# A change to a kernel

A Trainium2 kernel in raw Bass. Each change is traced through the code before it is run; then its result is given, and at the end why.

## The inputs

The reference program's inputs, by name, type and shape:

~~~text
x: float32 [1250, 512]
src: int32 [41250]
dst: int32 [41250]
edge_attr_512: float32 [41250, 512]
L0_gnn_virt_h: float32 [1, 512]
L0_gnn_virt_edge_index: int32 [2, 1]
L0_gnn_Wq: float32 [512, 512]
L0_gnn_Wk: float32 [512, 512]
L0_gnn_Wv: float32 [512, 512]
L0_gnn_bn_gamma: float32 [512]
L0_gnn_bn_beta: float32 [512]
L0_mix_w_qkv: float32 [512, 1536]
L0_mix_w_out: float32 [512, 512]
L0_mix_b_out: float32 [512]
L0_ffn_gate_w: float32 [8, 512]
L0_ffn_w1: float32 [8, 512, 128]
L0_ffn_b1: float32 [8, 128]
L0_ffn_w2: float32 [8, 128, 512]
L0_ffn_b2: float32 [8, 512]
L0_ffn_sw1: float32 [512, 512]
L0_ffn_sb1: float32 [512]
L0_ffn_sw2: float32 [512, 512]
L0_ffn_sb2: float32 [512]
L1_gnn_Wm: float32 [512, 512]
L1_gnn_bm: float32 [512]
L1_gnn_Wu: float32 [512, 1024]
L1_gnn_bu: float32 [512]
L1_gnn_gamma: float32 [512]
L1_gnn_beta: float32 [512]
L1_mix_qkv_w: float32 [1536, 512]
L1_mix_qkv_b: float32 [1536]
L1_mix_out_w: float32 [512, 512]
L1_mix_out_b: float32 [512]
L1_mix_ln_gamma: float32 [512]
L1_mix_ln_beta: float32 [512]
L1_ffn_attn_w: float32 [512, 1]
L1_ffn_attn_b: float32 [1]
L1_ffn_gate_w: float32 [512, 8]
L1_ffn_gate_b: float32 [8]
L1_ffn_w1: float32 [8, 512, 256]
L1_ffn_b1: float32 [8, 256]
L1_ffn_w2: float32 [8, 256, 512]
L1_ffn_b2: float32 [8, 512]
~~~

## The kernel

This version passes the check below. Parts that the changes do not touch are left out, as marked.

~~~python
import concourse.bass as bass
from concourse import mybir
from contextlib import ExitStack
import numpy as np
F32 = mybir.dt.float32
F32R = mybir.dt.float32r
BF16 = mybir.dt.bfloat16
FP16 = mybir.dt.float16
I32 = mybir.dt.int32
U32 = mybir.dt.uint32
U16 = mybir.dt.uint16
ALU = mybir.AluOpType
ACT = mybir.ActivationFunctionType
AX = mybir.AxisListType
ds = bass.ds
N = 1250
D = 512
E = 41250
H = 8
DH = D // H
P = 125
NT = N // P
NP = NT // 2
KT = D // 128
EC = 128
GC = 6
# ... lines 27 to 33 stand in the diff
        self.nc, self.ctx = nc, ctx
        self.banks = ctx.enter_context(nc.psum_tensor("banks", [128, 8, 512], F32))
        self.sems = []
    def sem(self, name):
        self.sems.append(self.nc.alloc_semaphore(name=name))
        return self.sems[-1]
    def clear(self):
        self.nc.clear_and_free_semaphores(self.sems)
        self.nc.all_engine_barrier()
# ... lines 43 to 284 stand in the diff
        for dram, hi, lo in pieces:
            rows = min(max(1, STAGE // hi.shape[-1]), hi.shape[1])
            self.pieces += [((dram, r, rows), hi[:, r:r + rows], lo[:, r:r + rows])
                            for r in range(0, hi.shape[1], rows)] if len(hi.shape) == 3 else [((dram, 0, 0), hi, lo)]
        self.stage = sb(f"{name}_stage", [128, stages, STAGE], F32)
        self.s_in = [k.sem(f"s_{name}_w_in{b}") for b in range(stages)]
        self.s_hi = k.sem(f"s_{name}_w_hi")
        self.s_lo = k.sem(f"s_{name}_w_lo")
    def view(self, n):
        hi = self.pieces[n][1]
        rows, size = hi.shape[0], hi.free_size()
        flat = self.stage[:rows, n % self.stages, 0:size]
        return flat if len(hi.shape) == 2 else flat.rearrange("p (a b) -> p a b", b=hi.shape[-1])
    def load(self, sp, *chosen, first=0, last=None):
        for n, ((dram, r, rows), _, _) in list(enumerate(self.pieces))[first:last]:
            if n >= self.stages:
                sp.wait_ge(self.s_lo, n - self.stages + 1)
# ... lines 302 to 306 left out
    def high(self, act):
        for n, (_, hi, _) in enumerate(self.pieces):
            act.wait_ge(self.s_in[n % self.stages], 16 * (n // self.stages + 1))
            act.copy(hi, self.view(n)).then_inc(self.s_hi, 1)
    def low(self, dve):
        for n, (_, hi, lo) in enumerate(self.pieces):
            dve.wait_ge(self.s_hi, n + 1)
            dve.tensor_tensor(lo, self.view(n), hi.bitcast(F32), ALU.subtract).then_inc(self.s_lo, 1)
    def split(self, pool):
        for n, (_, hi, lo) in enumerate(self.pieces):
            pool.wait_ge(self.s_in[n % self.stages], 16 * (n // self.stages + 1))
            pool.tensor_copy(hi, self.view(n)).then_inc(self.s_hi, 1)
            pool.wait_ge(self.s_hi, n + 1)
            pool.tensor_tensor(lo, self.view(n), hi.bitcast(F32), ALU.subtract).then_inc(self.s_lo, 1)
    def wait(self, pe, pieces=None):
        pe.wait_ge(self.s_lo, pieces or len(self.pieces))
def product(pe, out, lhs, rhs, at, terms, first=True, last=True):
    n = 0
    for term in terms:
        for a, b in ((0, 0), (0, 1), (1, 0)):
            l, r = at(lhs[a], rhs[b], term)
            n += 1
            ins = pe.matmul(out, l, r, start=first and n == 1, stop=last and n == 3 * len(terms))
    return ins
class Normed:
    def __init__(self, k, sb, name, x, mean, rstd, ident, bank, affine=None):
        self.k, self.x, self.mean, self.rstd, self.ident, self.bank = k, x, mean, rstd, ident, bank
        self.affine = affine
        self.xn = sb(f"{name}_xn", [P, 2, D], F32)
        self.hi = sb(f"{name}_hi", [128, KT, 2, P], F32R)
        self.lo = sb(f"{name}_lo", [128, KT, 2, P], F32R)
# ... lines 338 to 340 left out
        self.s_hi = k.sem(f"s_{name}_hi")
        self.s_lo = k.sem(f"s_{name}_lo")
# ... lines 343 to 368 left out
    def high(self, act, i, used=None, value=0, step=0, halves=(0, 1)):
        for h in halves:
            act.wait_ge(self.s_xt, 2 * i + h + 1)
            if used is not None:
                act.wait_ge(used, value + step * h)
            act.copy(self.hi[:, :, h, :], self.psum(h)).then_inc(self.s_hi, 1)
    def low(self, dve, i):
        for h in range(2):
            dve.wait_ge(self.s_xt, 2 * i + h + 1)
            dve.wait_ge(self.s_hi, 2 * i + h + 1)
            dve.tensor_tensor(self.lo[:, :, h, :], self.psum(h), self.hi[:, :, h, :].bitcast(F32),
                              ALU.subtract).then_inc(self.s_lo, 1)
    def wait(self, pe, i):
        pe.wait_ge(self.s_lo, 2 * i + 2)
# ... lines 383 to 386 left out
def chain(eng, sem, start=0):
    n = [start]
    def link(ins):
        n[0] += 1
        ins.then_inc(sem, 1)
        eng.wait_ge(sem, n[0])
    return link
class Stats:
    def __init__(self, k, sb, name, x, mean, rstd, again=None):
        self.x, self.mean, self.rstd, self.again = x, mean, rstd, again
        self.stats = sb(f"{name}_stats", [P, NT, k.nc.vector.BN_STATS_DIM], F32)
        self.mv = sb(f"{name}_mv", [P, NT, 2], F32)
        self.var = sb(f"{name}_var", [P, 2, NT], F32)
        self.s_bn = k.sem(f"s_{name}_bn")
# ... lines 401 to 403 left out
    def tile(self, dve, t, landed=None):
        if landed is not None:
            dve.wait_ge(landed, t * 16 + 16)
        dve.bn_stats(flat(self.stats, t), flat(self.x, t)).then_inc(self.s_bn, 1)
# ... lines 408 to 410 left out
    def finish(self, dve):
        mean, rstd, again, mv, var = self.mean, self.rstd, self.again, self.mv, self.var
        dve.wait_ge(self.s_bn, NT)
        for t in range(NT):
            dve.bn_aggr(mv[:, t, :], self.stats[:, t, :]).then_inc(self.s_ag, 1)
        dve.wait_ge(self.s_ag, NT)
        link = chain(dve, self.s_st)
# ... lines 418 to 428 left out
    def root(self, act):
        act.wait_ge(self.s_st, 2)
        act.activation(self.var[:, 1, :], self.var[:, 0, :], ACT.Sqrt).then_inc(self.s_sq, 1)
        if self.again is not None:
            act.wait_ge(self.s_st, 6)
            act.activation(self.var[:, 1, :], self.var[:, 0, :], ACT.Sqrt).then_inc(self.s_sq, 1)
def attention_phase(k, x, y, mean, rstd, counts, counts_d, ident, Wq, Wk, Wv):
    nc = k.nc
    banks = k.banks
    with ExitStack() as ctx:
        def sb(name, shape, dt):
            return ctx.enter_context(nc.sbuf_tensor(name, shape, dt))
# ... lines 441 to 443 left out
        with ExitStack() as inner:
# ... lines 445 to 464 left out
            def _(sp):
                w.load(sp)
                late.load(sp)
                sp.dma_start(counts_d.rearrange("t p a d -> p t a d"), counts[:, :, :, :]).then_inc(s_stc, 16)
                sp.wait_ge(s_stc, 16)
            @block.gpsimd
            def _(pool):
                pool.memset(vs[:, :, :, DH:DH + 1], 1.0).then_inc(s_one, 1)
                late.split(pool)
            @block.tensor
            def _(pe):
                xt.transposes(pe, 0)
                w.wait(pe, len(w.pieces) // 2)
                with pe.Fori(0, NP) as i:
                    xt.wait(pe, i)
                    xt.transposes(pe, i + 1)
                    for a in range(4):
                        pe.wait_ge(s_kl, 4 * i + a + 1)
                        product(pe, banks[:, 2 + a % 2, 0:2 * P], wk, xt.parts(), feature_tile(a),
                                range(KT)).then_inc(s_kp, 1)
                    w.wait(pe)
                    for h in range(2):
                        pe.wait_ge(s_vc, 2 * i + h + 1)
                        ins = product(pe, banks[:P, 4 + h, :], xt.parts(), wv, half_of(h), range(KT))
                        ins.then_inc(s_vp, 1)
# ... lines 490 to 533 left out
        on = sb("on", [P, 2, D // 2], F32)
# ... lines 535 to 548 left out
        block = ctx.enter_context(nc.Block())
# ... lines 550 to 644 left out
        def _(dve):
# ... lines 646 to 655 left out
            def divide(i, q):
                dve.wait_ge(s_ot, H * i + HG * (q + 1))
                out = banks[:P, 0:2, 0:HG * (DH + 1)].rearrange("p g (h d) -> p g h d", d=DH + 1)
                first = 6 * (2 * i + q)
# ... lines 660 to 681 left out
            with dve.Fori(0, NP) as i:
                clip(i, 0)
                for n in range(NU):
# ... lines 685 to 689 left out
                    cnt = counts[:, ds(2 * i, 2), 2 * u:2 * u + 2, :].rearrange("p g j d -> p j g d")
# ... lines 691 to 708 left out
def mix_phase(k, name, x, y, mean, rstd, ident, mask_in, head_cols, head_rows, wqkv, qkv_b, q_cols, wout, out_b, affine=None, base=None,
              norm=None):
    nc, banks = k.nc, k.banks
    with ExitStack() as ctx:
        def sb(nm, shape, dt):
            return ctx.enter_context(nc.sbuf_tensor(f"{name}_{nm}", shape, dt))
        def sem(nm):
            return k.sem(f"s_{name}_{nm}")
# ... lines 717 to 726 left out
        with ExitStack() as inner:
# ... lines 728 to 739 left out
            stats = Stats(k, sbi, f"{name}s", x, base[0], base[1], again=rstd) if base else None
# ... lines 741 to 757 left out
            s_one, s_f, s_w, s_wh = sem("one"), sem("f"), sem("w"), sem("wh")
# ... lines 759 to 792 left out
            def _(pool):
                pool.memset(ones[:, :], 1.0).then_inc(s_one, 1)
                late.split(pool)
                if norm:
                    pool.sem_inc(s_ba, 1)
                    pool.memset(sums_sq[:, :], 0.0).then_inc(s_ba, 1)
                    with pool.Fori(0, NP) as i:
                        for h in range(2):
                            pool.wait_ge(s_ba, 2 * i + h + 2)
                            pool.wait_ge(s_bs, 2 * i + h + 1)
                            pool.tensor_tensor(sums_sq[:, :], sums_sq[:, :], sq[:, h, :], ALU.add).then_inc(s_ba, 1)
            @block.tensor
            def _(pe):
# ... lines 806 to 828 left out
                def sums(i):
                    for h in range(2):
                        pe.wait_ge(s_kl, 2 * i + h + 1)
                        pe.wait_ge(s_vl, 2 * i + h + 3)
                        for j in range(KT):
                            c = slice(128 * j, 128 * (j + 1))
                            for a, b in ((vh, kh), (vh, kl), (vl, kh)):
                                pe.matmul(banks[:, 6, c], a[:, h, c], b[:, h, c], start=False, stop=False,
                                          skip_group_check=True)
# ... lines 838 to 856 left out
            def _(act):
# ... lines 858 to 861 left out
                with act.Fori(0, NP) as i:
                    for h in range(2):
                        if bias:
                            act.wait_ge(s_kb, 2 * i + h + 1)
                            src = kb[:, h, :]
                        else:
                            act.wait_ge(s_kp, 2 * i + h + 1)
                            src = banks[:P, 2 + h, :]
# ... lines 870 to 973 left out
        block = ctx.enter_context(nc.Block())
        def tile(a, t):
            return a[:, ds(t, 1), :].rearrange("p a f -> p (a f)")
# ... lines 977 to 1117 left out
def flat(a, t):
    return a[:, ds(t, 1), :].rearrange("p a f -> p (a f)")
def plain(a, b, c):
    return a[:, c, :], b[:, c, :]
def experts_phase(k, x, mean, rstd, ident, sel, gate_w, w1, sw1, w2, sw2, b1_cols, b2_rows):
    nc, banks = k.nc, k.banks
    EX, FT = 8, 12
    with ExitStack() as ctx:
        def sb(nm, shape, dt):
            return ctx.enter_context(nc.sbuf_tensor(f"moe_{nm}", shape, dt))
        def sem(nm):
            return k.sem(f"s_moe_{nm}")
        v1 = [sb(f"v1{a}", [128, KT, 1024], F32R) for a in range(2)]
# ... lines 1131 to 1145 left out
        stats = Stats(k, sb, "st1", x, mean, rstd)
# ... lines 1147 to 1159 left out
        s_ct = sem("ct")
# ... lines 1161 to 1168 left out
        block = ctx.enter_context(nc.Block())
# ... lines 1170 to 1172 left out
        def _(sp):
            sp.dma_start(b1[:, :], b1_cols).then_inc(s_bl, 16)
            sp.dma_start(hp[0:EX, :, :].rearrange("p a b -> p (a b)"), sel[:, 0:4 * P]).then_inc(s_bl, 16)
            sp.dma_start(hr[0:EX, :, :].rearrange("p a b -> p (a b)"), sel[:, 4 * P:8 * P]).then_inc(s_bl, 16)
            sp.dma_start(g1[0:EX, 0:2, :, :].rearrange("p a b c -> p (a b c)")[:, 0:EX * 128 - 8 * P],
                         sel[:, 8 * P:EX * 128]).then_inc(s_bl, 16)
            w.load(sp)
            late.load(sp)
        @block.gpsimd
        def _(pool):
            pool.iota(iota8[:, :], [[1, EX]], base=0, channel_multiplier=0,
                      allow_small_or_imprecise_dtypes=True).then_inc(s_c0, 1)
            late.split(pool)
# ... lines 1186 to 1273 left out
                def link(ins):
                    n[0] += 1
                    ins.then_inc(s_gs, 1)
                    dve.wait_ge(s_gs, LINKS * i + n[0])
# ... lines 1278 to 1327 left out
def graph_phase(k, x, y, mean, rstd, ident, deg, counts_d, esum_d, wm, wu, bias_rows, gamma, beta):
    nc, banks = k.nc, k.banks
    with ExitStack() as ctx:
        def sb(nm, shape, dt):
            return ctx.enter_context(nc.sbuf_tensor(f"gn_{nm}", shape, dt))
        def sem(nm):
            return k.sem(f"s_gn_{nm}")
# ... lines 1335 to 1348 left out
        at = [sb(f"at{a}", [128, KT, 2, P], F32R) for a in range(2)]
# ... lines 1350 to 1353 left out
        stats = sb("stats", [P, NT, nc.vector.BN_STATS_DIM], F32)
# ... lines 1355 to 1364 left out
        s_at = sem("at")
# ... lines 1366 to 1373 left out
        block = ctx.enter_context(nc.Block())
# ... lines 1375 to 1400 left out
        def _(pool):
            late.split(pool)
            pool.wait_ge(s_row, 32)
            with pool.Fori(0, NT) as t:
                pool.tensor_tensor(flat(y, t), flat(y, t), row[:, 1, :], ALU.add).then_inc(s_yb, 1)
        @block.tensor
        def _(pe):
# ... lines 1408 to 1424 left out
            with pe.Fori(0, NP) as i:
# ... lines 1426 to 1448 left out
                for h in range(2):
                    out = banks[:P, 4 + h, :]
                    product(pe, out, xt.parts(), wus, half_of(h), range(KT), last=False)
                    product(pe, out, mt, wus, lambda a, b, c: (a[:, c, h, :], b[:, KT + c, :]), range(KT), first=False,
                            last=False)
# ... lines 1454 to 1491 left out
        def _(dve):
# ... lines 1493 to 1565 left out
            for t in range(NT):
                dve.bn_aggr(mv[:, t, :], stats[:, t, :]).then_inc(s_bs, 1)
# ... lines 1568 to 1584 left out
def pooled_phase(k, x, mean, rstd, ident, attn_w, attn_b, gate_w, gate_b, w1, b1_cols, w2, b2, out):
    nc, banks = k.nc, k.banks
    EX, HT, TOP = 8, 2, 2
    with ExitStack() as ctx:
        def sb(nm, shape, dt):
            return ctx.enter_context(nc.sbuf_tensor(f"po_{nm}", shape, dt))
        def sem(nm):
            return k.sem(f"s_po_{nm}")
# ... lines 1593 to 1595 left out
        with ExitStack() as inner:
# ... lines 1597 to 1615 left out
            stats = Stats(k, sbi, "st3", x, mean, rstd)
            s_in, s_c, s_x, s_m, s_w, s_s = sem("in"), sem("c"), sem("x"), sem("m"), sem("w"), sem("s")
            s_pa, s_se = sem("pa"), sem("se")
            s_all, s_e, s_pl, s_gl, s_ge, s_gb = sem("all"), sem("e"), sem("pl"), sem("gl"), sem("ge"), sem("gb")
            block = inner.enter_context(nc.Block())
            @block.sync
            def _(sp):
                sp.dma_start(aw[:, :], attn_w.partition_broadcast(P)).then_inc(s_in, 16)
                sp.dma_start(ab[:, :], attn_b.partition_broadcast(P)).then_inc(s_in, 16)
                sp.dma_start(gw[:, :, :], gate_w.rearrange("(c p) e -> p c e", p=128)).then_inc(s_in, 16)
                sp.dma_start(gb[:, :], gate_b.partition_broadcast(1)).then_inc(s_in, 16)
            @block.gpsimd
            def _(pool):
                pool.memset(ones[:, :], 1.0)
                pool.iota(iota8[:, :], [[1, EX]], base=0, channel_multiplier=0,
                          allow_small_or_imprecise_dtypes=True).then_inc(s_c, 1)
                pool.wait_ge(s_in, 64)
                for t in range(NT):
                    pool.wait_ge(s_x, t + 1)
                    if t >= 2:
                        pool.wait_ge(s_w, t - 1)
                    pool.tensor_tensor(xw[:, t % 2, :], xa[:, t, :], aw[:, :], ALU.mult).then_inc(s_m, 1)
                pool.wait_ge(s_s, 4)
                pool.partition_all_reduce(glob[:, :], top[:, 0:1], 128, bass.bass_isa.ReduceOp.max).then_inc(s_all, 1)
            @block.vector
            def _(dve):
# ... lines 1642 to 1644 left out
                for t in range(NT + 2):
                    if t < NT:
                        dve.tensor_scalar(xa[:, t, :], x[:, t, :], mean[:, t:t + 1], rstd[:, t:t + 1], ALU.subtract,
                                          ALU.mult).then_inc(s_x, 1)
                    if t >= 2:
                        dve.wait_ge(s_m, t - 1)
                        dve.tensor_reduce(sc[:, 0, t - 2:t - 1], xw[:, t % 2, :], AX.X, ALU.add).then_inc(s_w, 1)
# ... lines 1652 to 1658 left out
                dve.wait_ge(s_all, 1)
                link(dve.tensor_scalar(top[:, 1:2], glob[:, :], -1.0, None, ALU.mult))
                dve.wait_ge(s_e, 1)
                dve.tensor_reduce(esum[:, :], sc[:, 1, :], AX.X, ALU.add).then_inc(s_se, 1)
# ... lines 1663 to 1679 left out
                for j, seen in ((0, r1[:, 3]), (1, r1[:, 4])):
                    best, least = r0[:, 3 + j:4 + j], r0[:, 5:6]
# ... lines 1682 to 1697 left out
            def _(act):
                stats.root(act)
                act.wait_ge(s_s, 5)
                act.activation(sc[:, 1, :], sc[:, 0, :], ACT.Exp, bias=top[:P, 1:2]).then_inc(s_e, 1)
                act.wait_ge(s_s, 10)
                act.activation(r1[:, 2], r1[:, 1], ACT.Exp).then_inc(s_ge, 1)
            @block.tensor
            def _(pe):
                pe.wait_ge(s_c, 1)
                pe.wait_ge(s_e, 1)
                pe.wait_ge(s_pa, NT)
                for c in range(KT):
                    pe.matmul(banks[:, 0, c:c + 1], acc[:, c * 128:(c + 1) * 128], ones[:, 0:1], start=True, stop=True)
                pe.wait_ge(s_se, 1)
                pe.matmul(banks[:, 1, 0:1], ones[:, :], esum[:, :], start=True, stop=True).then_inc(s_pl, 1)
                pe.wait_ge(s_s, 7)
                for c in range(KT):
                    ins = pe.matmul(banks[0:1, 2, 0:EX], pl[:, c:c + 1], gw[:, c, :], start=c == 0, stop=c == KT - 1)
                ins.then_inc(s_gl, 1)
                pe.wait_ge(s_gb, 1)
                pe.matmul(banks[:P, 3, 0:TOP], ones[0:1, 0:P], gn[:, :], start=True, stop=True).then_inc(s_gb, 1)
        FT = TOP * HT
        v1 = [sb(f"v1{a}", [128, KT, FT * 128], F32R) for a in range(2)]
# ... lines 1721 to 1739 left out
        s_b1, s_one = sem("b1"), sem("one")
# ... lines 1741 to 1747 left out
        block = ctx.enter_context(nc.Block())
        @block.sync
        def _(sp):
            e = [sp.value_load(chosen[0:1, j:j + 1], min_val=0, max_val=EX - 1) for j in range(TOP)]
            for j in range(TOP):
                sp.dma_start(b1[:, j * HT:(j + 1) * HT], b1_cols[ds(e[j], 1)].rearrange("a p f -> (a p) f"))\
                  .then_inc(s_b1, 16)
            w.load(sp, e)
            with sp.Fori(0, NT) as t:
                sp.wait_ge(s_y, TOP * t + TOP + 2)
                sp.dma_start(out[ds(t * P, P), :], flat(x, t)).then_inc(s_out, 16)
            sp.wait_ge(s_out, NT * 16)
# ... lines 1760 to 1782 left out
        def _(act):
# ... lines 1784 to 1787 left out
            with act.Fori(0, NP) as i:
                for f in range(FT):
# ... lines 1790 to 1794 left out
                    act.copy(ht[0][:, f, :, :].rearrange("p h n -> p (h n)"), hf[:, f % 2, :]).then_inc(s_hh, 1)
# ... lines 1796 to 1801 left out
        def _(dve):
# ... lines 1803 to 1808 left out
            with dve.Fori(0, NP) as i:
                xt.rows(dve, i + 1)
                for f in range(FT):
                    dve.wait_ge(s_hh, FT * i + f + 1)
                    dve.tensor_tensor(ht[1][:, f, :, :].rearrange("p h n -> p (h n)"), hf[:, f % 2, :],
                                      ht[0][:, f, :, :].bitcast(F32).rearrange("p h n -> p (h n)"),
                                      ALU.subtract).then_inc(s_hl, 1)
                xt.low(dve, i + 1)
                for n in range(2 * TOP):
# ... lines 1818 to 1822 left out
                    dve.scalar_tensor_tensor(flat(x, t), eo[:, n % 2, :], gcol[:, j:j + 1], flat(x, t), ALU.mult,
                                             ALU.add).then_inc(s_y, 1)
def graph_transformer(nc, x_in, src, dst, edge_attr, ident_in, mask_in, head_cols, head_rows, sel_in, mean_in,
                      wq, wk, wv, bn_gamma, bn_beta, mix0_wqkv, mix0_wout, mix0_bout,
                      f0_gate, f0_w1, f0_sw1, f0_w2, f0_sw2, f0_b1, f0_b2,
                      gn_wm, gn_wu, gn_bias, gn_gamma, gn_beta,
                      mix1_wqkv, mix1_b, mix1_bq, mix1_wout, mix1_bout, mix1_gamma, mix1_beta,
                      f1_attn_w, f1_attn_b, f1_gate_w, f1_gate_b, f1_w1, f1_b1, f1_w2, f1_b2, out):
    counts_d = nc.dram_tensor("edge_counts", [NT, P, NT, P], U16).ap()
    esum_d = nc.dram_tensor("edge_sums", [NT, P, D], F32).ap()
    with ExitStack() as ctx:
        k = Kernel(nc, ctx)
        ident = k.keep("ident", [128, 128], F32)
        mean = k.keep("mean", [P, NT], F32)
# ... lines 1837 to 1843 stand in the diff
            with ExitStack() as inner:
                def sb(name, shape, dt):
# ... lines 1846 to 1857 stand in the diff
                      norm=(mean_in, bn_gamma, bn_beta))
            x, y = y, x
            experts_phase(k, x, mean, rstd, ident, sel_in, f0_gate, f0_w1, f0_sw1, f0_w2, f0_sw2, f0_b1, f0_b2)
            k.clear()
            mix_phase(k, "mix1", x, y, mean, again, ident, mask_in, head_cols, head_rows, mix1_wqkv, mix1_b, mix1_bq, mix1_wout, mix1_bout,
                      affine=(mix1_gamma, mix1_beta), base=(mean, rstd))
            graph_phase(k, x, y, mean, rstd, ident, deg, counts_d, esum_d, gn_wm, gn_wu, gn_bias, gn_gamma, gn_beta)
            pooled_phase(k, y, mean, rstd, ident, f1_attn_w, f1_attn_b, f1_gate_w, f1_gate_b, f1_w1, f1_b1, f1_w2, f1_b2, out)
def lay_out(i):
    def swap(name, *axes):
        return i[name].transpose(*axes) if axes else i[name].T
    def edges(name, pad):
        a = np.pad(i[name], (0, G * GE - E), constant_values=pad)
        return a.reshape(G * GC, EC).T
    bm, bu = i["L1_gnn_bm"], i["L1_gnn_bu"]
    zero = np.zeros_like(bm)
    return {
        "x": i["x"],
        "src": edges("src", 4095),
        "dst": edges("dst", N),
        "edge_attr": np.pad(i["edge_attr_512"], ((0, G * GE - E), (0, 0))),
# ... lines 1879 to 1883 left out
        "mean_of_nodes": np.full((128, 128), 1.0 / N, np.float32),
# ... lines 1885 to 1915 left out
~~~

## The check

Each version is built for the chip and then run in the instruction-level simulator with its race detector on. The run must end, and the outputs must be finite and agree with the reference within bounds. A version can fail by a data race, a semaphore race, a deadlock, NaN or inf, wrong values, a read of memory that it has not written, or a refusal by the build. The simulator fills memory that was never written with NaN and refuses most reads of bytes that still belong to an earlier tile.

## Change 1, to the kernel above

~~~diff
--- before.py
+++ after.py
@@ -27,7 +27,9 @@
 GE = GC * EC
 G = -(-E // GE)
 STAGE = 2 * D
-POOL_LO = (0, 1, 3, 4)
+CH = G * GC
+UP = 3
+WIN = 64
 EPS = 1e-5
 class Kernel:
     def __init__(self, nc, ctx):
@@ -43,242 +45,230 @@
         self.sems = []
     def keep(self, name, shape, dt):
         return self.ctx.enter_context(self.nc.sbuf_tensor(name, shape, dt))
-def edge_phase(k, src, dst, edge_attr, counts, esum_d, deg, ident, x_in, x, stats):
+def edge_phase(k, src, dst, edge_attr, counts, esum_d, deg, ident, ident_in, x_in, x, stats):
     nc = k.nc
     ctx = ExitStack()
     with ctx:
         def sb(name, shape, dt):
             return ctx.enter_context(nc.sbuf_tensor(name, shape, dt))
         SW = 418
-        idx_i = sb("idx_i", [128, 2, G * GC], I32)
-        dst_f = sb("dst_f", [128, G * GC], F32)
-        src_f = sb("src_f", [128, G * GC], F32)
-        gext = sb("gext", [128, 2, G], F32)
-        gall = sb("gall", [128, 2, G], F32)
-        tcol = sb("tcol", [1, 2, NT, G], F32)
-        gnum = sb("gnum", [1, 2, NT, G], F32)
-        tmask = sb("tmask", [1, 3, NT, G], F32)
-        tlim = sb("tlim", [1, 6, NT], F32)
-        tab = sb("tab", [1, 3, NT], I32)
+        NS = 2 * UP
+        CP = CH // 3
+        W2 = 2 * NT
+        SHIFT = 16 * CH
+        wins = ((0, WIN), (WIN, P))
+        idx_i = sb("idx_i", [128, 2, CH], I32)
+        dst_f = sb("dst_f", [128, 2 * CH], F32)
+        src_f = sb("src_f", [128, 2 * CH], F32)
+        cext = sb("cext", [CP, 2, 3], F32)
+        wlim = sb("wlim", [CP, 2, W2, 3], F32)
+        cnum = sb("cnum", [CP, 2, W2, 3], F32)
+        wmask = sb("wmask", [CP, 3, W2, 3], F32)
+        wext = sb("wext", [CP, 2 * W2], F32)
+        wcol = sb("wcol", [2 * W2, 1], F32)
+        span = sb("span", [1, 8, NT, 2], F32)
+        ni = sb("ni", [1, 2, NT], I32)
+        nf = sb("nf", [1, 6, NT], F32)
+        tab = sb("tab", [1, 4, NT], I32)
         iota_s = sb("iota_s", [128, 3 * SW], FP16)
-        iota_t = sb("iota_t", [128, NT, P + 1], FP16)
-        raw = sb("raw", [128, GC, D], F32)
-        e_hi = sb("e_hi", [128, GC, D], F32R)
-        e_lo = sb("e_lo", [128, GC, D], F32R)
-        oh_s = sb("oh_s", [128, GC, 3 * SW], BF16)
-        oh_d = sb("oh_d", [128, GC, P + 1], F32R)
+        raw = sb("raw", [128, NS, D], F32)
+        oh_s = sb("oh_s", [128, NS, 3 * SW], BF16)
+        oh_d = sb("oh_d", [128, NS, WIN], F32)
         oh_db = oh_d[:, :, :].bitcast(BF16).rearrange("p c (n two) -> p c n two", two=2)[:, :, :, 1]
-        zero_b = sb("zero_b", [128, D], BF16)
-        ct = sb("ct", [128, 3 * SW], F32)
-        es = sb("es", [P, D], F32)
-        s_idx = k.sem("s_idx")
+        ct = sb("ct", [P, 3 * SW], F32)
+        es = sb("es", [P, 2, D], F32)
+        s_const = k.sem("s_const")
+        s_dstin = k.sem("s_dstin")
+        s_srcin = k.sem("s_srcin")
         s_iota = k.sem("s_iota")
         s_big = k.sem("s_big")
+        s_dst = k.sem("s_dst")
+        s_rows = k.sem("s_rows")
         s_prep = k.sem("s_prep")
-        s_all = k.sem("s_all")
+        s_wt = k.sem("s_wt")
         s_tab = k.sem("s_tab")
-        s_raw = [k.sem(f"s_raw{c}") for c in range(GC)]
-        s_hi = [k.sem(f"s_hi{c}") for c in range(GC)]
-        s_lo = [k.sem(f"s_lo{c}") for c in range(GC)]
-        s_oh = [k.sem(f"s_oh{c}") for c in range(GC)]
-        s_use = [k.sem(f"s_use{c}") for c in range(GC)]
+        s_raw = [k.sem(f"s_raw{c}") for c in range(NS)]
+        s_oh = [k.sem(f"s_oh{c}") for c in range(NS)]
+        s_use = [k.sem(f"s_use{c}") for c in range(NS)]
         s_fin = k.sem("s_fin")
         s_ct = k.sem("s_ct")
         s_es = k.sem("s_es")
-        s_ste = k.sem("s_ste")
-        s_x = k.sem("s_x")
-        s_xu = k.sem("s_xu")
+        s_ste = [k.sem(f"s_ste{b}") for b in range(2)]
+        s_x = [k.sem(f"s_x{b}") for b in range(2)]
         s_tr = k.sem("s_tr")
         s_tre = k.sem("s_tre")
         banks = k.banks
         block = ctx.enter_context(nc.Block())
         edge_h = edge_attr.rearrange("(c p) f -> c p f", p=EC)
         def visits(eng, t):
-            v0 = eng.value_load(tab[0:1, 0, ds(t, 1)], min_val=0, max_val=NT * G)
-            v1 = eng.value_load(tab[0:1, 1, ds(t, 1)], min_val=1, max_val=NT * G)
+            v0 = eng.value_load(tab[0:1, 0, t:t + 1], min_val=0, max_val=NT * CH)
+            v1 = eng.value_load(tab[0:1, 1, t:t + 1], min_val=1, max_val=NT * CH)
             return v0, v1
+        def first_chunks(eng, t):
+            return [eng.value_load(tab[0:1, 2 + w, t:t + 1], min_val=0, max_val=2 * SHIFT) for w in range(2)]
         @block.sync
         def _(sp):
-            sp.dma_start(idx_i[:, 0, :], src).then_inc(s_idx, 16)
-            sp.dma_start(idx_i[:, 1, :], dst).then_inc(s_idx, 16)
+            sp.dma_start(idx_i[:, 1, :], dst).then_inc(s_dstin, 16)
+            sp.dma_start(idx_i[:, 0, :], src).then_inc(s_srcin, 16)
             sp.wait_ge(s_tab, 1)
-            with sp.Fori(0, NT) as t:
+            for t in range(NT):
                 v0, v1 = visits(sp, t)
-                shift = sp.value_load(tab[0:1, 2, ds(t, 1)], min_val=0, max_val=2 * NT * G)
+                at = first_chunks(sp, t)
                 with sp.Fori(v0, v1) as v:
-                    g = sp.snap(nc.s_assert_within(v + shift - NT * G, 0, G - 1))
-                    for c in range(GC):
-                        sp.wait_ge(s_lo[c], v + 1)
-                        sp.dma_start(raw[:, c, :], edge_h[ds(GC * g + c, 1), :, :].rearrange("a p f -> (a p) f"))\
-                          .then_inc(s_raw[c], 16)
-            sp.wait_ge(s_ste, NT * 16 + 16)
-            sp.wait_ge(s_x, NT * 16 + 16)
+                    for j in range(UP):
+                        for w in range(2):
+                            c = 2 * j + w
+                            n = sp.snap(UP * v + at[w] + (j - SHIFT))
+                            g = sp.snap(nc.s_assert_within(n - (n > CH - 1) * (n - (CH - 1)), 0, CH - 1))
+                            sp.wait_ge(s_use[c], v + 1)
+                            sp.dma_start(raw[:, c, :], edge_h[ds(g, 1), :, :].rearrange("a p f -> (a p) f"))\
+                              .then_inc(s_raw[c], 16)
+            for b in range(2):
+                sp.wait_ge(s_ste[b], NP * 16)
         @block.gpsimd
         def _(pool):
-            pool.iota(tcol[:, 0, :, :], [[P, NT], [0, G]], base=0, channel_multiplier=0,
+            pool.iota(wlim[:, 0, :, :].rearrange("p (t w) c -> p t w c", w=2), [[P, NT], [WIN, 2], [0, 3]], base=0,
+                      channel_multiplier=0, allow_small_or_imprecise_dtypes=True)
+            pool.iota(wlim[:, 1, :, :].rearrange("p (t w) c -> p t w c", w=2), [[P, NT], [P - WIN, 2], [0, 3]],
+                      base=WIN, channel_multiplier=0, allow_small_or_imprecise_dtypes=True)
+            pool.iota(cnum[:, 0, :, :], [[0, W2], [-CP, 3]], base=CH, channel_multiplier=-1,
                       allow_small_or_imprecise_dtypes=True)
-            pool.iota(tcol[:, 1, :, :], [[P, NT], [0, G]], base=P, channel_multiplier=0,
-                      allow_small_or_imprecise_dtypes=True)
-            pool.iota(gnum[:, 0, :, :], [[0, NT], [1, G]], base=1, channel_multiplier=0,
-                      allow_small_or_imprecise_dtypes=True)
-            pool.iota(gnum[:, 1, :, :], [[0, NT], [-1, G]], base=G, channel_multiplier=0,
+            pool.iota(cnum[:, 1, :, :], [[0, W2], [CP, 3]], base=1, channel_multiplier=1,
                       allow_small_or_imprecise_dtypes=True).then_inc(s_iota, 1)
-            pool.wait_ge(s_prep, 5)
-            pool.partition_all_reduce(gall[:, :, :].rearrange("p a g -> p (a g)"),
-                                      gext[:, :, :].rearrange("p a g -> p (a g)"), 128,
-                                      bass.bass_isa.ReduceOp.max).then_inc(s_all, 1)
             pool.iota(iota_s[:, :], [[1, 3 * SW]], base=0, channel_multiplier=0,
-                      allow_small_or_imprecise_dtypes=True)
-            pool.iota(iota_t[:, :, :], [[P, NT], [1, P + 1]], base=0, channel_multiplier=0,
                       allow_small_or_imprecise_dtypes=True).then_inc(s_big, 1)
-            for c in POOL_LO:
-                pool.sem_inc(s_lo[c], 1)
-            pool.wait_ge(s_tab, 1)
-            with pool.Fori(0, NT) as t:
-                v0, v1 = visits(pool, t)
-                with pool.Fori(v0, v1) as v:
-                    for c in POOL_LO:
-                        pool.wait_ge(s_hi[c], v + 1)
-                        pool.wait_ge(s_use[c], v + 1)
-                        pool.tensor_tensor(e_lo[:, c, :], raw[:, c, :], e_hi[:, c, :].bitcast(F32),
-                                           ALU.subtract).then_inc(s_lo[c], 1)
-        @block.scalar
-        def _(act):
-            def rows_of(t):
-                act.dma_start(flat(x, t), x_in[ds(t * P, P), :]).then_inc(s_x, 16)
-            rows_of(0)
-            act.sem_inc(s_es, 1)
-            act.sem_inc(s_ste, 16)
-            act.sem_inc(s_ct, 1)
-            act.wait_ge(s_tab, 1)
-            with act.Fori(0, NT) as t:
-                v0, v1 = visits(act, t)
-                with act.Fori(v0, v1) as v:
-                    for c in range(GC):
-                        act.wait_ge(s_raw[c], v * 16 + 16)
-                        act.wait_ge(s_use[c], v + 1)
-                        act.copy(e_hi[:, c, :], raw[:, c, :]).then_inc(s_hi[c], 1)
-                act.wait_ge(s_fin, t + 1)
-                act.wait_ge(s_tr, t + 1)
-                act.copy(ct[:P, :].rearrange("p (b f) -> p b f", b=3), banks[:P, 0:3, 0:SW]).then_inc(s_ct, 1)
-                act.wait_ge(s_ste, t * 16 + 16)
-                act.copy(es[:, :], banks[:P, 3, :]).then_inc(s_es, 1)
-                act.wait_ge(s_ct, t + 2)
-                act.copy(deg[:, ds(t, 1)], ct[:P, N:N + 1])
-                act.wait_ge(s_xu, t + 1)
-                rows_of(act.snap(nc.s_assert_within((t + 1) % NT, 0, NT - 1)))
-                act.wait_ge(s_es, t + 2)
-                act.dma_start(esum_d[ds(t, 1), :, :].rearrange("t p f -> (t p) f"),
-                              es[:, :]).then_inc(s_ste, 16)
-            stats.root(act)
         @block.vector
         def _(dve):
-            dve.wait_ge(s_idx, 32)
-            dve.tensor_copy(src_f[:, :], idx_i[:, 0, :]).then_inc(s_prep, 1)
-            dve.tensor_copy(dst_f[:, :], idx_i[:, 1, :]).then_inc(s_prep, 1)
-            def counts_out(t):
-                dve.tensor_copy(counts[:, ds(t, 1), 0:8, :].rearrange("p t (b a) f -> p (t b) (a f)", b=2),
-                                banks[:P, 4:6, 0:4 * P])
-                dve.tensor_copy(counts[:, ds(t, 1), 8:NT, :].rearrange("p t a f -> p (t a f)"),
-                                banks[:P, 6, 0:2 * P]).then_inc(s_tre, 1)
-            dve.memset(banks[:, 4:7, :], 0.0)
-            dve.memset(oh_s[:, :, N:], 1.0)
-            dve.memset(zero_b[:, :], 0.0).then_inc(s_prep, 1)
-            dve.wait_ge(s_prep, 3)
-            dg = dst_f[:, :].rearrange("p (g c) -> p g c", c=GC)
-            dve.tensor_reduce(gext[:, 0, :], dg, AX.X, ALU.max).then_inc(s_prep, 1)
-            dve.tensor_reduce(gext[:, 1, :], dg, AX.X, ALU.min, negate=True).then_inc(s_prep, 1)
-            dve.wait_ge(s_all, 1)
+            dve.memset(dst_f[:, CH:], float(N)).then_inc(s_dst, 1)
+            dve.memset(src_f[:, CH:], 4095.0).then_inc(s_dst, 1)
+            dve.memset(oh_s[:, :, N:], 1.0).then_inc(s_dst, 1)
+            dve.wait_ge(s_dstin, 16)
+            dve.tensor_copy(dst_f[:, 0:CH], idx_i[:, 1, :]).then_inc(s_dst, 1)
+            dve.wait_ge(s_srcin, 16)
+            dve.tensor_copy(src_f[:, 0:CH], idx_i[:, 0, :]).then_inc(s_dst, 1)
+            link = chain(dve, s_prep)
+            dve.wait_ge(s_rows, 1)
+            dst_rows = banks[:CP, 7, 0:3 * EC].rearrange("p (c e) -> p c e", e=EC)
+            link(dve.tensor_reduce(cext[:, 0, :], dst_rows, AX.X, ALU.max))
+            link(dve.tensor_reduce(cext[:, 1, :], dst_rows, AX.X, ALU.min))
             dve.wait_ge(s_iota, 1)
-            step = [5]
-            def link(ins):
-                step[0] += 1
-                ins.then_inc(s_prep, 1)
-                dve.wait_ge(s_prep, step[0])
-            gmax = gall[0:1, 0:1, :].to_broadcast([1, NT, G])
-            gmin = gall[0:1, 1:2, :].to_broadcast([1, NT, G])
-            link(dve.tensor_tensor(tmask[:, 0], gmax, tcol[:, 0], ALU.is_ge))
-            link(dve.scalar_tensor_tensor(tmask[:, 1], gmin, -1.0, tcol[:, 1], ALU.mult, ALU.is_lt))
-            link(dve.tensor_tensor(tmask[:, 2], tmask[:, 0], tmask[:, 1], ALU.mult))
-            link(dve.tensor_tensor(tmask[:, 0], tmask[:, 2], gnum[:, 0], ALU.mult))
-            link(dve.tensor_tensor(tmask[:, 1], tmask[:, 2], gnum[:, 1], ALU.mult))
-            hi, lo, cnt, one, v1, v0 = (tlim[:, i, :] for i in range(6))
-            link(dve.tensor_reduce(hi, tmask[:, 0], AX.X, ALU.max))
-            link(dve.tensor_reduce(lo, tmask[:, 1], AX.X, ALU.max))
-            link(dve.tensor_scalar(lo, lo, -1.0, float(G), ALU.mult, ALU.add))
-            link(dve.tensor_scalar(lo, lo, float(G - 1), None, ALU.min))
-            link(dve.tensor_tensor(cnt, hi, lo, ALU.subtract))
-            link(dve.tensor_scalar(cnt, cnt, 1.0, None, ALU.max))
-            link(dve.memset(one, 1.0))
-            link(dve.tensor_tensor_scan(v1, one, cnt, 0.0, ALU.mult, ALU.add))
-            link(dve.tensor_tensor(v0, v1, cnt, ALU.subtract))
-            link(dve.tensor_tensor(lo, lo, v0, ALU.subtract))
-            link(dve.tensor_copy(tab[:, 0, :], v0))
-            link(dve.tensor_copy(tab[:, 1, :], v1))
-            link(dve.tensor_scalar(tab[:, 2, :], lo, float(NT * G), None, ALU.add))
-            for c in range(GC):
-                if c not in POOL_LO:
-                    dve.sem_inc(s_lo[c], 1)
+            most = cext[:, 0:1, :].to_broadcast([CP, W2, 3])
+            least = cext[:, 1:2, :].to_broadcast([CP, W2, 3])
+            link(dve.tensor_tensor(wmask[:, 0], most, wlim[:, 0], ALU.is_ge))
+            link(dve.tensor_tensor(wmask[:, 1], least, wlim[:, 1], ALU.is_lt))
+            link(dve.tensor_tensor(wmask[:, 2], wmask[:, 0], wmask[:, 1], ALU.mult))
+            link(dve.tensor_tensor(wmask[:, 0], wmask[:, 2], cnum[:, 0], ALU.mult))
+            link(dve.tensor_tensor(wmask[:, 1], wmask[:, 2], cnum[:, 1], ALU.mult))
+            link(dve.tensor_reduce(wext[:, :], wmask[:, 0:2, :, :].rearrange("p a w c -> p (a w) c"), AX.X, ALU.max))
+            dve.wait_ge(s_wt, 1)
+            link(dve.tensor_reduce(wcol[:, :], banks[0:2 * W2, 6, 0:CP], AX.X, ALU.max))
+            dve.wait_ge(s_wt, 2)
+            ends = banks[0:1, 6, 128:128 + 2 * W2].rearrange("p (a t w) -> p a t w", a=2, w=2)
+            link(dve.tensor_scalar(span[:, 0], ends[:, 0], -1.0, float(CH), ALU.mult, ALU.add))
+            link(dve.tensor_tensor(span[:, 1], ends[:, 1], span[:, 0], ALU.subtract))
+            link(dve.tensor_reduce(nf[:, 0, :], span[:, 1], AX.X, ALU.max))
+            link(dve.tensor_scalar(nf[:, 1, :], nf[:, 0, :], 3.0 * UP, float(UP - 1), ALU.max, ALU.add))
+            link(dve.tensor_scalar(ni[:, 0, :], nf[:, 1, :], 171.0, None, ALU.mult))
+            link(dve.tensor_scalar(ni[:, 1, :], ni[:, 0, :], 9, None, ALU.arith_shift_right))
+            link(dve.tensor_copy(nf[:, 2, :], ni[:, 1, :]))
+            link(dve.memset(nf[:, 3, :], 1.0))
+            link(dve.tensor_tensor_scan(nf[:, 4, :], nf[:, 3, :], nf[:, 2, :], 0.0, ALU.mult, ALU.add))
+            link(dve.tensor_tensor(nf[:, 5, :], nf[:, 4, :], nf[:, 2, :], ALU.subtract))
+            link(dve.tensor_copy(tab[:, 0, :], nf[:, 5, :]))
+            link(dve.tensor_copy(tab[:, 1, :], nf[:, 4, :]))
+            for w in range(2):
+                link(dve.scalar_tensor_tensor(span[:, 2 + w, :, 0], nf[:, 5, :], -float(UP), span[:, 0, :, w],
+                                              ALU.mult, ALU.add))
+                link(dve.tensor_scalar(tab[:, 2 + w, :], span[:, 2 + w, :, 0], float(SHIFT), None, ALU.add))
             dve.sem_inc(s_tab, 1)
             dve.wait_ge(s_big, 1)
-            with dve.Fori(0, NT) as t:
+            dve.wait_ge(s_dst, 5)
+            for t in range(NT):
                 v0, v1 = visits(dve, t)
-                shift = dve.value_load(tab[0:1, 2, ds(t, 1)], min_val=0, max_val=2 * NT * G)
+                at = first_chunks(dve, t)
                 with dve.Fori(v0, v1) as v:
-                    g = dve.snap(nc.s_assert_within(v + shift - NT * G, 0, G - 1))
-                    for c in range(GC):
-                        chunk = ds(g * GC + c, 1)
-                        dve.wait_ge(s_use[c], v + 1)
-                        dve.tensor_scalar(oh_s[:, c, 0:N], iota_s[:, 0:N], src_f[:, chunk], None, ALU.is_equal)
-                        tile_nodes = iota_t[:, ds(t, 1), :].rearrange("p a f -> p (a f)")
-                        dve.tensor_scalar(oh_d[:, c, :], tile_nodes, dst_f[:, chunk], None,
-                                          ALU.is_equal).then_inc(s_oh[c], 1)
-                        if c not in POOL_LO:
-                            dve.wait_ge(s_hi[c], v + 1)
-                            dve.tensor_tensor(e_lo[:, c, :], raw[:, c, :], e_hi[:, c, :].bitcast(F32),
-                                              ALU.subtract).then_inc(s_lo[c], 1)
-                stats.tile(dve, t, s_x)
-                dve.wait_ge(stats.s_bn, t + 1)
-                dve.sem_inc(s_xu, 1)
-                dve.wait_ge(s_tr, t + 1)
-                counts_out(dve.snap(nc.s_assert_within((t + NT - 1) % NT, 0, NT - 1)))
-            dve.wait_ge(s_tr, NT + 1)
-            dve.wait_ge(s_tre, NT)
-            counts_out(NT - 1)
+                    for j in range(UP):
+                        for w, (lo, hi) in enumerate(wins):
+                            c = 2 * j + w
+                            g = dve.snap(nc.s_assert_within(UP * v + at[w] + (j - SHIFT), 0, 2 * CH - 1))
+                            dve.wait_ge(s_use[c], v + 1)
+                            dve.tensor_scalar(oh_d[:, c, 0:hi - lo], iota_s[:, t * P + lo:t * P + hi],
+                                              dst_f[:, ds(g, 1)], None, ALU.is_equal)
+                            dve.tensor_scalar(oh_s[:, c, 0:N], iota_s[:, 0:N], src_f[:, ds(g, 1)], None,
+                                              ALU.is_equal).then_inc(s_oh[c], 1)
+                dve.wait_ge(s_x[t % 2], t // 2 * 16 + 16)
+                stats.tile(dve, t)
             stats.finish(dve)
         @block.tensor
         def _(pe):
-            for c in range(GC):
+            pe.wait_ge(s_const, 16)
+            pe.wait_ge(s_dst, 4)
+            for c in range(3):
+                ins = pe.transpose(banks[:CP, 7, c * EC:(c + 1) * EC], dst_f[:, c * CP:(c + 1) * CP], ident[:, :])
+            ins.then_inc(s_rows, 1)
+            pe.wait_ge(s_prep, 8)
+            pe.transpose(banks[0:2 * W2, 6, 0:CP], wext[:, :], ident[:CP, :CP]).then_inc(s_wt, 1)
+            pe.wait_ge(s_prep, 9)
+            pe.transpose(banks[0:1, 6, 128:128 + 2 * W2], wcol[:, :], ident[:2 * W2, :2 * W2]).then_inc(s_wt, 1)
+            for c in range(NS):
                 pe.sem_inc(s_use[c], 1)
-            pe.sem_inc(s_tr, 1)
             pe.wait_ge(s_tab, 1)
-            with pe.Fori(0, NT) as t:
+            def visit(v, s, first, last):
+                for j in range(UP):
+                    start, stop = first and j == 0, last and j == UP - 1
+                    for w in range(2):
+                        pe.wait_ge(s_oh[2 * j + w], v + 1)
+                    for b in range(3):
+                        for w, (lo, hi) in enumerate(wins):
+                            pe.matmul(banks[lo:hi, 4 * s + b, 0:SW], oh_db[:, 2 * j + w, 0:hi - lo],
+                                      oh_s[:, 2 * j + w, b * SW:(b + 1) * SW], start=start, stop=stop, skip_group_check=True)
+                    for w in range(2):
+                        pe.wait_ge(s_raw[2 * j + w], v * 16 + 16)
+                    for w, (lo, hi) in enumerate(wins):
+                        ins = pe.matmul(banks[lo:hi, 4 * s + 3, :], oh_d[:, 2 * j + w, 0:hi - lo], raw[:, 2 * j + w, :],
+                                        start=start, stop=stop, skip_group_check=True)
+                        ins.then_inc(s_fin if stop and w else s_use[2 * j + w], 1)
+            def counts_back(t):
+                pe.wait_ge(s_ct, t + 1)
+                for a in range(NT):
+                    ins = pe.transpose(banks[:P, 4 * (t % 2) + a // 4, a % 4 * P:(a % 4 + 1) * P],
+                                       ct[:, a * P:(a + 1) * P], ident[:P, :P])
+                ins.then_inc(s_tr, 1)
+            for t in range(NT):
                 v0, v1 = visits(pe, t)
-                pe.wait_ge(s_ct, t + 1)
-                pe.wait_ge(s_es, t + 1)
-                for b in range(3):
-                    pe.matmul(banks[:P, b, 0:SW], zero_b[:, 0:P], zero_b[:, 0:SW], start=True, stop=False)
-                pe.matmul(banks[:P, 3, :], zero_b[:, 0:P], zero_b[:, :], start=True, stop=False)
-                with pe.Fori(v0, v1) as v:
-                    for c in range(GC):
-                        pe.wait_ge(s_oh[c], v + 1)
-                        for b in range(3):
-                            pe.matmul(banks[:P, b, 0:SW], oh_db[:, c, 0:P], oh_s[:, c, b * SW:(b + 1) * SW],
-                                      start=False, stop=False)
-                        pe.wait_ge(s_hi[c], v + 1)
-                        pe.matmul(banks[:P, 3, :], oh_d[:, c, 0:P], e_hi[:, c, :], start=False, stop=False)
-                        pe.wait_ge(s_lo[c], v + 2)
-                        pe.matmul(banks[:P, 3, :], oh_d[:, c, 0:P], e_lo[:, c, :], start=False,
-                                  stop=False).then_inc(s_use[c], 1)
-                for b in range(3):
-                    pe.matmul(banks[:P, b, 0:SW], zero_b[:, 0:P], zero_b[:, 0:SW], start=False, stop=True)
-                pe.matmul(banks[:P, 3, :], zero_b[:, 0:P], zero_b[:, :], start=False, stop=True).then_inc(s_fin, 1)
-                pe.wait_ge(s_ct, t + 2)
-                pe.wait_ge(s_tre, t + 1)
-                for a in range(NT):
-                    last = pe.transpose(banks[:P, 4 + a // 4, a % 4 * P:(a % 4 + 1) * P], ct[:P, a * P:(a + 1) * P],
-                                        ident[:P, :P])
-                last.then_inc(s_tr, 1)
+                if t >= 2:
+                    pe.wait_ge(s_tre, t - 1)
+                    pe.wait_ge(s_es, t - 1)
+                visit(v0, t % 2, True, False)
+                if t:
+                    counts_back(t - 1)
+                with pe.Fori(v0 + 1, v1 - 1) as v:
+                    visit(v, t % 2, False, False)
+                visit(v1 - 1, t % 2, False, True)
+            counts_back(NT - 1)
+        @block.scalar
+        def _(act):
+            act.dma_start(ident[:, :], ident_in).then_inc(s_const, 16)
+            act.dma_start(x[:, 0, :], x_in[0:P, :]).then_inc(s_x[0], 16)
+            for t in range(NT):
+                s = t % 2
+                act.wait_ge(s_fin, t + 1)
+                act.sem_inc(s_use[NS - 1], 1)
+                if t >= 2:
+                    act.wait_ge(s_ste[s], t // 2 * 16)
+                act.copy(es[:, s, :], banks[:P, 4 * s + 3, :]).then_inc(s_es, 1)
+                act.copy(deg[:, t:t + 1], banks[:P, 4 * s + 2, N - 2 * SW:N - 2 * SW + 1])
+                act.copy(ct[:, :].rearrange("p (b f) -> p b f", b=3), banks[:P, 4 * s:4 * s + 3, 0:SW]).then_inc(s_ct, 1)
+                if t + 1 < NT:
+                    act.dma_start(x[:, t + 1, :], x_in[(t + 1) * P:(t + 2) * P, :]).then_inc(s_x[1 - s], 16)
+                act.wait_ge(s_es, t + 1)
+                act.dma_start(esum_d[t], es[:, s, :]).then_inc(s_ste[s], 16)
+                act.wait_ge(s_tr, t + 1)
+                act.copy(counts[:, t, 0:8, :].rearrange("p (b a) f -> p b (a f)", b=2),
+                         banks[:P, 4 * s:4 * s + 2, 0:4 * P])
+                act.copy(counts[:, t, 8:NT, :].rearrange("p a f -> p (a f)"),
+                         banks[:P, 4 * s + 2, 0:2 * P]).then_inc(s_tre, 1)
+            stats.root(act)
 class Weights:
     def __init__(self, k, sb, name, pieces, stages=2):
         self.pieces, self.stages = [], stages
@@ -1837,7 +1827,6 @@
         rstd = k.keep("rstd", [P, NT], F32)
         again = k.keep("again", [P, NT], F32)
         deg = k.keep("deg", [P, NT], F32)
-        s_const = k.sem("s_const")
         with ExitStack() as rows:
             x = rows.enter_context(nc.sbuf_tensor("rows_x", [P, NT, D], F32))
             y = rows.enter_context(nc.sbuf_tensor("rows_y", [P, NT, D], F32))
@@ -1846,12 +1835,7 @@
                     return inner.enter_context(nc.sbuf_tensor(name, shape, dt))
                 counts = sb("counts", [P, NT, NT, P], U16)
                 stats = Stats(k, sb, "st0", x, mean, rstd)
-                with nc.Block() as block:
-                    @block.sync
-                    def _(sp):
-                        sp.dma_start(ident[:, :], ident_in).then_inc(s_const, 16)
-                        sp.wait_ge(s_const, 16)
-                edge_phase(k, src, dst, edge_attr, counts, esum_d, deg, ident, x_in, x, stats)
+                edge_phase(k, src, dst, edge_attr, counts, esum_d, deg, ident, ident_in, x_in, x, stats)
                 attention_phase(k, x, y, mean, rstd, counts, counts_d, ident, wq, wk, wv)
             k.clear()
             mix_phase(k, "mix0", x, y, mean, rstd, ident, mask_in, head_cols, head_rows, mix0_wqkv, None, None, mix0_wout, mix0_bout,
~~~

### Trace

1. The hunks, in order.
 - Constants: `POOL_LO` goes; `CH = G * GC`, `UP = 3`, `WIN = 64` come. With GE = 768, G = 54, so CH = 324.
 - `edge_phase` tiles: the t loop is unrolled, with two node windows (0,64) and (64,125), NS = 6 slots, CP = 108, W2 = 20, SHIFT = 5184. `e_hi`, `e_lo`, `iota_t` and `zero_b` go; `oh_d` is F32 `[128, 6, 64]`; `es` has two slots.
 - Semaphores: `s_use`, `s_oh`, `s_raw` per slot; `s_ste`, `s_x` per parity; new `s_dst`, `s_rows`, `s_wt`, `s_const`.
 - sync: clamped chunk loads. gpsimd: iotas only. vector: table, one-hots, stats. tensor: banks 0..3 and 4..7 by t % 2. scalar: evacuation, x loads, `ident` load.
 - Main function: the `ident` block goes and `ident_in` is passed down.

2. `ident`. The removed block waited on `s_const`. Now act issues the load and `pe.wait_ge(s_const, 16)` precedes the first transpose. Later phases start after the block. Closed.

3. Table inputs. Does PE read `dst_f` early? The DVE increments of `s_dst` run: memset dst (1), memset src (2), memset oh_s (3), copy dst (4), copy src (5). PE waits for 4 and reads columns 0..323 in three groups of 108, all written by the copy. DVE is strict FIFO by the Trainium skill's TensorE page, so 4 means these four. Output is `[108, 384]` in bank 7, fully written. DVE then waits `s_rows`.

4. `s_prep` counts: the two cext reduces give 1, 2; masks 3 to 7; `wext` 8; `wcol` 9. PE waits 8 before transposing `wext` `[108,40]` into `banks[0:40, 6, 0:108]`, and 9 before `wcol` `[40,1]` into `banks[0:1, 6, 128:168]`. DVE's read of the first result is finished at 9, so bank 6 is not shared in time. `s_wt` 1 and 2 match. The transposes of bank 6 and the reduces of bank 7 are over before `s_tab`.

5. Table values. `wlim[:,0]` = 125t + 64w and `wlim[:,1]` = 64 + 125t + 61w: starts 0, 64 and ends 64, 125 for t = 0. `cnum[:,0]` = 324 - chunk, `cnum[:,1]` = chunk + 1, with chunk = 108c + p as in the transposes. So `span[:,0]` is the first chunk and `span[:,1]` the length.
 Trips: max(length, 9) + 2, times 171, shifted right by 9. Smallest 11·171 = 1881 → 3. Largest 326·171 = 55746 → 108 = floor(326/3). The error of 171/512 over 1/3 reaches 0.21 there, below the 1/3 needed to spoil a floor. At least three visits exist, so first, middle and last on PE never coincide.
 `at` = first − 3·v0 + 5184; n = first + 3(v−v0) + j. The scan gives v1 and v0 consistently. All integers are exact in fp32.

6. sp clamps n to 323; DVE uses n unclamped up to 647, where `dst_f` is 1250, which equals no `iota_s` value below 1250, so the one-hot is zero while chunk 323 is loaded. Chunks in range but outside the window match no node of it. The columns from 324 up are written by the memsets, and `dve.wait_ge(s_dst, 5)` covers them. `iota_s` in FP16 holds up to 1253, exact. No NaN enters by 0·NaN since every loaded row comes from the padded `edge_attr`.

7. Slot semaphores. `s_use[c]` starts at 1. On visit v, sp and DVE wait v + 1, PE's attribute matmul increments. On the last visit slot 5's matmul increments `s_fin` instead, and `act.sem_inc(s_use[NS - 1], 1)` stands in. Can these two incrementers race? Act waits `s_fin` t+1, which follows all PE increments of that tile. PE's next increment of slot 5 needs `s_oh[5]`, which DVE gives only after seeing act's. The order is total; each wait is met one way. Counts stay at v + 1 across tiles.
 `s_raw[c]` has one load in flight: the next needs `s_use`, after PE's wait for v·16 + 16. `s_oh` is incremented by the second of two DVE writes, so `oh_d` is done too.

8. PSUM groups. Both windows write one bank with start=True at j = 0 of the first visit. Does the second clear the first's bits? The Trainium skill's PSUM page makes the zero region bank × written quadrants: 0:64 is quadrants 0–1, 64:125 is quadrants 2–3. Disjoint. The row tile is the same full K = 128, so the different-row-tile collision does not arise; output starts 0 and 64 are legal column tiles. Operands: BF16 with BF16, F32 with F32. The one-hot times fp32 needs no split. The BF16 view takes the high half of 1.0, which is 1.0. `w=1` uses only 61 columns, those written.

9. Bank reuse. Tile t set s: PE waits `s_tre` ≥ t−1 and `s_es` ≥ t−1 for t ≥ 2, i.e. tile t−2 fully evacuated. `counts_back(t-1)` writes the other set after `s_ct` ≥ t, after act's deg and ct copies in FIFO; it touches banks 0–2 of the set, while es reads the fourth. The counts copies read after `s_tr`. Copies for tile t read set t % 2 while PE works on the other. `ct` has one buffer: act waits `s_tr` t+1 before the next tile's copy. Column 1250 is 414 in the third bank, filled by the 1.0 columns, so deg is right.

10. Deadlock. Tile t's first visit needs `s_use[5]` from act's early sem_inc at t−1, before act waits `s_tr`. Act's `s_tr` ≥ t needs `counts_back(t-1)`, which follows that visit. PE at t = 2 waits `s_tre` 1: act's tile 0 end, needing `counts_back(0)` issued during tile 1. DVE at the end of tile t waits for x[t], loaded by act at t−1 before its `s_tr` wait. t = 9: `counts_back(9)` after the loop feeds act's last wait. No cycle.

11. DMA counts. `s_x[0]`: x0, then x2 issued after `s_fin` 2, whose one-hots follow DVE's wait of 16; no two in flight unresolved. x9 gives `s_x[1]` = 80, the wait at t = 9. `s_ste[s]`: t = 2 waits 16, last 64; sp waits 80 = five stores. `es` slots follow.

12. Legality. ACT writes U16 `counts` in SBUF from fp32 PSUM; the values are exact integers. The `n > CH - 1` product, expression loop bounds, and registers over ten unrolled tiles rest on builder behaviour; the Trainium skill does not say. SBUF shrinks, since `e_hi`, `e_lo`, `iota_t` go; semaphores fall too.

13. Forecast: no ordering or value fault stands. The riskiest new access is the two windows' start matmuls sharing a bank, closed by the quadrant split in `wins = ((0, WIN), (WIN, P))`; next is slot 5's mixed increments, closed by `act.wait_ge(s_fin, t + 1)`. The remaining doubt is a builder refusal over register expressions.

Verdict before the run: it passes the check (chance of passing: 77 in 100).

### Result

The version passed the check. It also gave the right result on a Trainium2 chip.

## Why change 1 passed

A near version failed with a semaphore race:

~~~text
SemaphoreRace: Activation (I-5331) increments semaphore 137:s_x from 16 to 32 and is not ordered after DVE (I-2180)'s wait for it >= 16, which can be met by Activation (I-5326) (incremented it to 16) and also by this update: on hardware the wait may pass after either.
~~~

From that version to this one:

~~~diff
--- before.py
+++ after.py
@@ -95,5 +95,5 @@
         s_es = k.sem("s_es")
         s_ste = [k.sem(f"s_ste{b}") for b in range(2)]
-        s_x = k.sem("s_x")
+        s_x = [k.sem(f"s_x{b}") for b in range(2)]
         s_tr = k.sem("s_tr")
         s_tre = k.sem("s_tre")
@@ -197,5 +197,6 @@
                             dve.tensor_scalar(oh_s[:, c, 0:N], iota_s[:, 0:N], src_f[:, ds(g, 1)], None,
                                               ALU.is_equal).then_inc(s_oh[c], 1)
-                stats.tile(dve, t, s_x)
+                dve.wait_ge(s_x[t % 2], t // 2 * 16 + 16)
+                stats.tile(dve, t)
             stats.finish(dve)
         @block.tensor
@@ -249,5 +250,5 @@
         def _(act):
             act.dma_start(ident[:, :], ident_in).then_inc(s_const, 16)
-            act.dma_start(x[:, 0, :], x_in[0:P, :]).then_inc(s_x, 16)
+            act.dma_start(x[:, 0, :], x_in[0:P, :]).then_inc(s_x[0], 16)
             for t in range(NT):
                 s = t % 2
@@ -257,11 +258,10 @@
                     act.wait_ge(s_ste[s], t // 2 * 16)
                 act.copy(es[:, s, :], banks[:P, 4 * s + 3, :]).then_inc(s_es, 1)
+                act.copy(deg[:, t:t + 1], banks[:P, 4 * s + 2, N - 2 * SW:N - 2 * SW + 1])
                 act.copy(ct[:, :].rearrange("p (b f) -> p b f", b=3), banks[:P, 4 * s:4 * s + 3, 0:SW]).then_inc(s_ct, 1)
                 if t + 1 < NT:
-                    act.dma_start(x[:, t + 1, :], x_in[(t + 1) * P:(t + 2) * P, :]).then_inc(s_x, 16)
+                    act.dma_start(x[:, t + 1, :], x_in[(t + 1) * P:(t + 2) * P, :]).then_inc(s_x[1 - s], 16)
                 act.wait_ge(s_es, t + 1)
                 act.dma_start(esum_d[t], es[:, s, :]).then_inc(s_ste[s], 16)
-                act.wait_ge(s_ct, t + 1)
-                act.copy(deg[:, t:t + 1], ct[:, N:N + 1])
                 act.wait_ge(s_tr, t + 1)
                 act.copy(counts[:, t, 0:8, :].rearrange("p (b a) f -> p b (a f)", b=2),
~~~

The easiest place to break was the row load. Act issues x0 before its loop and x1 after `act.wait_ge(s_fin, t + 1)` at t = 0. `s_fin` 1 follows DVE's one-hots of tile 0, but DVE waits for x0 only after them. So x1 can be in flight, or landed, before that wait runs, and nothing makes act wait for x0.

The near version counted every load on one `s_x`. The message says that: I-5326 brings it to 16, I-5331 from 16 to 32, and DVE's I-2180 waits for 16, which either can meet. The Trainium skill's DMA page gives the rule: one semaphore per in-flight slot, since engine increments of a later DMA can fill an earlier one's count.

Here `s_x[1 - s]` alternates. The next increment of `s_x[0]` is x2, issued after `s_fin` 2; that needs the one-hots of tile 1, which DVE issues after `dve.wait_ge(s_x[t % 2], t // 2 * 16 + 16)` at tile 0. In the old kernel one `s_x` was safe because act waited on `s_xu`, which the change removed. The near diff also moves the `deg` copy; the message does not concern it.

The trace in hindsight. The forecast was right. Step 11 decided it: "x2 issued after `s_fin` 2, whose one-hots follow DVE's wait of 16". The recount agrees: five loads bring `s_x[1]` to 80, the last `s_ste` wait is 64, sp waits 80, the longest tile gives 108 trips, and DVE's index ends at 647. Step 13 named the window matmuls and slot 5 as riskiest; the near run failed on `s_x` instead, which step 11 had closed. Step 12's doubt, resting on a guess about register expressions and loop bounds, is settled: the build accepts them, and the reported chip run gave the right result.

To carry over. When a change removes the handshake that kept one DMA load behind the consumer's wait for the previous one, check whether two loads can be in flight on one counting semaphore. If so, and a wait counts only some of the loads in flight, keep such a handshake or give each in-flight slot its own semaphore, with the next load on it ordered after that wait or after the increments that the wait counted.
